# A change to a kernel

A Trainium2 kernel in Tile. Each change is traced through the code before it is run; then its result is given, and at the end why.

## The inputs

From the reference program:

~~~python
kernel_name = 'mk_adj_resnorm_d2_adj_512_ea45e1'
~~~

The reference program's inputs, by name, type and shape:

~~~text
x: float32 [3327, 512]
adj: float32 [3327, 3327]
L0_gnn_W: float32 [4, 512, 128]
L0_gnn_b: float32 [4, 128]
L0_gnn_a_self: float32 [4, 128]
L0_gnn_a_neigh: float32 [4, 128]
L1_gnn_W_sa: float32 [512, 512]
L1_gnn_a_sa: float32 [1, 1024]
L1_gnn_W_gcnb: float32 [512, 512]
L1_gnn_b_gcnb: float32 [512]
L1_gnn_Wa: float32 [1, 1024]
L1_gnn_ba: float32 [1]
L1_gnn_Wb: float32 [1, 1024]
L1_gnn_bb: float32 [1]
~~~

## The kernel

This version passes the check below. Parts that the changes do not touch are left out, as marked.

~~~python
from contextlib import ExitStack
import concourse.bass as bass
import concourse.tile as tile
from concourse import mybir
from concourse.masks import make_identity
from concourse._compat import with_exitstack
F32 = mybir.dt.float32
AF = mybir.ActivationFunctionType
ALU = mybir.AluOpType
AX = mybir.AxisListType
PSUM = bass.MemoryType.PSUM
P = 128
LN_EPS = 1e-5
I32 = mybir.dt.int32
BF16 = mybir.dt.bfloat16
BIG = 1e30
NEG = 1e10
NG = (12, 14)
S = 24
CAPS = (14, 12, 11, 10, 9, 9, 8, 8, 7, 6, 6, 5) + (14, 13, 11, 10, 10, 9, 9, 8, 8, 7, 7, 6, 5, 4)
STAIRS = (50, 30, 18, 11, 7, 5, 3, 2, 1, 1)
LW = 32
ND = 25
LEVELS = 4
U = 6
GB = 7
AT = 12
NCOL = 8
GRP = 4
CH = 512
def halves_of(nt):
    return [
        [m0 + 4 * c + s for s in range(4) for c in range(4) if m0 + 4 * c + s < m1] for m0, m1 in ((0, 16), (16, nt))
    ]
def pairs_of(nt):
    ms = sum(halves_of(nt), [])
    return list(zip(ms[::2], ms[1::2]))
def row_bcast(src, n, offset=0):
    return bass.AP(tensor=src.tensor, offset=src.offset + offset, ap=[[0, P], [1, n]])
def load_rows(nc, dst, src, rows):
    cut = rows - rows % 16
    if cut:
        nc.sync.dma_start(dst[:cut], src[:cut])
    if cut < rows:
        nc.sync.dma_start(dst[cut:rows], src[cut:rows])
def top8(nc, pool, dst, src, width, tag, i):
    for r in range(S // 8):
        nc.vector.max(dst[:, 8 * r : 8 * r + 8], src)
        if 8 * (r + 1) < S:
            rest = pool.tile([P, width], F32, tag=f"top{tag}", name=f"top{tag}{i}_{r}", bufs=2)
            nc.vector.match_replace(rest, dst[:, 8 * r : 8 * r + 8], src, 0.0)
            src = rest
# ... lines 53 to 77 left out
):
    nc = tc.nc
    N, F = out.shape
    NP = x.shape[0]
    H, FO = a_self.shape
    KT = F // P
    NT = NP // P
    assert len(CAPS) == NT == sum(NG) and NP == N + 1
    HC = F // 2 + H
    ROW = F + 2 * H
    chunks = list(range(0, NP, CH))
    T0 = (0, NG[0])
    B = len(STAIRS)
# ... lines 91 to 93 left out
    const = ctx.enter_context(tc.tile_pool(name="const", bufs=1))
    dram = ctx.enter_context(tc.tile_pool(name="dram", bufs=1, space=bass.MemoryType.DRAM))
    table0 = dram.tile([NP, ROW], F32, name="table0")
    table1 = dram.tile([NP, ROW], F32, name="table1")
    own1 = dram.tile([NG[1] * P, 2, ROW], F32, name="own1")
    lists0 = dram.tile([NG[0] * P, LW], I32, name="lists0")
    def scatter(group, dst, rows, src, last=None):
        put = nc.gpsimd.indirect_dma_start(
            out=dst, out_offset=bass.IndirectOffsetOnAxis(ap=rows, axis=0), in_=src, in_offset=None,
            bounds_check=last, oob_is_err=last is None,
        ).ins
        tc.declare_no_dep(put, group=group, reason="their rows are disjoint")
        tc.add_to_no_dep_group(group, put)
        nc.gpsimd.nop(nofuse=True)
    x1a = ctx.enter_context(tc.tile_pool(name="x1a", bufs=1))
    x1 = [x1a.tile([P, NG[0], ROW], F32, name="x1a"), None]
    srt = [const.tile([P, n, LW], I32, name=f"srt{i}") for i, n in enumerate(NG)]
    ident = const.tile([P, P], F32, name="ident")
    ones = const.tile([P, P], F32, name="ones")
    bias0 = const.tile([P, F], F32, name="bias0")
    bias_g = const.tile([P, F], F32, name="bias_g")
    bias8 = const.tile([P, NCOL], F32, name="bias8")
    ovf = const.tile([P, NT, 3], F32, name="ovf")
    v1 = const.tile([P, KT, NCOL], F32, name="v1")
    v1sum = const.tile([P, NCOL], F32, name="v1sum")
    selves = const.tile([P, NT], F32, name="selves")
    to_row = const.tile([P, P], F32, name="to_row")
    to_node = const.tile([P, P], F32, name="to_node")
    step_of = const.tile([P, B], F32, name="step_of")
    no_step = const.tile([P, B], F32, name="no_step")
    ids2 = [const.tile([P, 1], I32, name=f"ids2_{g}") for g in range(2)]
    es2 = [const.tile([P, H], F32, name=f"es2_{g}") for g in range(2)]
    def place(j):
        return (0, j) if j < NG[0] else (1, j - NG[0])
    def own(j):
        g, i = place(j)
        return srt[g][:, i, 0:1]
    def row1(j):
        g, i = place(j)
        return x1[g][:, i, :]
    def slots(j):
        return S + 1 if j in T0 else CAPS[j] + 1
    ls = ctx.enter_context(tc.tile_pool(name="ls", bufs=1, side="right"))
    p0 = tc.alloc_tile_pool(name="p0", bufs=1, side="right")
    psl = tc.alloc_tile_pool(name="psl", bufs=1, space=PSUM, side="right")
    pj = tc.alloc_tile_pool(name="pj", bufs=1, side="left")
    psf = tc.alloc_tile_pool(name="psf", bufs=2, space=PSUM, side="left")
    w0 = pj.tile([P, KT, 2, HC], F32, name="w0")
    nc.sync.dma_start(w0, W0)
    a_rows = []
    for s, a in enumerate((a_neigh, a_self)):
        a_row = pj.tile([P, F], F32, name=f"a_row{s}")
        nc.scalar.dma_start(a_row, row_bcast(a, F))
        a_rows.append(a_row)
    xcs = {}
    def load_x(i):
        if i < len(chunks):
            cw = min(CH, NP - chunks[i])
            xc = xcs[i] = pj.tile([P, KT, CH], F32, tag="xc", name=f"xc{i}", bufs=3)
            nc.sync.dma_start(xc[:, :, :cw], xB[i] if cw == CH else xL)
    halves = halves_of(NT)
    loaded = {}
    def load_adj(i):
        cw = min(CH, NP - chunks[i])
        for q, (a, b) in enumerate(pairs_of(NT)):
            at = p0.tile([P, 2, CH], F32, tag="at", name=f"at{i}_{a}", bufs=AT)
            nc.sync.dma_start(at[:, :, :cw], adjB[i, q] if cw == CH else adjL[q])
            ones_of = at.bitcast(BF16).rearrange("p t (n w) -> p t n w", w=2)[:, :, :cw, 1]
            loaded[i, a], loaded[i, b] = ones_of[:, 0], ones_of[:, 1]
    load_x(0)
    wsa0 = pj.tile([P, KT, F], F32, name="wsa0")
    nc.scalar.dma_start(wsa0, W_sa.rearrange("(k p) o -> p k o", p=P))
    asa_rows = []
    for s in range(2):
        a_row = pj.tile([P, F], F32, name=f"asa_row{s}")
        nc.scalar.dma_start(a_row, row_bcast(a_sa, F, s * F))
        asa_rows.append(a_row)
    load_x(1)
    for i in range(len(chunks)):
        load_adj(i)
        load_x(i + 2)
    nc.vector.memset(ones, 1.0)
    make_identity(nc, ident)
    pow2 = p0.tile([P, 4, 32], BF16, name="pow2")
    nc.gpsimd.memset(pow2, 0.0)
    pq = p0.tile([P, 8], I32, name="pq")
    nc.gpsimd.iota(pq, pattern=[[-16, 8]], base=0, channel_multiplier=1)
    inside = p0.tile([P, 8], F32, name="inside")
    nc.vector.tensor_scalar(inside, pq, 0, None, ALU.is_ge)
    upto = p0.tile([P, 8], F32, name="upto")
    nc.vector.tensor_scalar(upto, pq, 15, None, ALU.is_le)
    nc.vector.tensor_mul(inside, inside, upto)
    nc.vector.tensor_scalar(inside, inside, 256.0, None, ALU.mult)
    nc.vector.tensor_scalar(pq, pq, 127, None, ALU.add)
    nc.vector.tensor_scalar(pq, pq, 23, None, ALU.logical_shift_left)
    for s in range(4):
        nc.vector.tensor_mul(pow2[:, s, 8 * s : 8 * s + 8], inside, pq.bitcast(F32))
    less1 = p0.tile([P, P], BF16, name="less1")
    nc.vector.tensor_scalar(less1, ident, -1.0, None, ALU.mult)
    blk = p0.tile([P, 2], F32, name="blk")
    nc.gpsimd.iota(
        blk, pattern=[[P, 2]], base=0, channel_multiplier=1, allow_small_or_imprecise_dtypes=True
    )
    NM = max(NG)
    degs = p0.tile([P, ND, NM], F32, name="degs")
    nc.gpsimd.iota(
        degs, pattern=[[-1, ND], [0, NM]], base=ND - 1, channel_multiplier=0,
        allow_small_or_imprecise_dtypes=True,
    )
    before = p0.tile([P, P], F32, name="before")
    nc.gpsimd.memset(before, 1.0)
    nc.gpsimd.affine_select(
        before, before, pattern=[[1, P]], compare_op=ALU.is_gt, fill=0.0, base=0, channel_multiplier=-1
    )
    all1 = p0.tile([P, ND * NM], F32, name="all1")
    nc.gpsimd.memset(all1, 1.0)
    st0 = p0.tile([P, NG[0], LW], I32, name="st0")
    nc.gpsimd.memset(st0, 0)
    nc.gpsimd.iota(st0[:, :, 0], pattern=[[P, NG[0]]], base=0, channel_multiplier=1)
    nc.gpsimd.iota(st0[:, :, S + 1], pattern=[[P, NG[0]]], base=0, channel_multiplier=1)
    count = dict(channel_multiplier=1, allow_small_or_imprecise_dtypes=True)
    W1 = S + 2 + H
    st1 = ls.tile([P, NG[1], W1], F32, name="st1")
    nc.gpsimd.iota(st1[:, :, 0], pattern=[[P, NG[1]]], base=NG[0] * P, **count)
    nc.gpsimd.iota(st1[:, :, S + 1], pattern=[[P, NG[1]]], base=0, **count)
    ids_f = p0.tile([P, NT], F32, name="ids_f")
    nc.gpsimd.iota(ids_f, pattern=[[P, NT]], base=0, **count)
    count["channel_multiplier"] = 0
    columns = ls.tile([P, P], F32, name="columns")
    nc.gpsimd.iota(columns, pattern=[[1, P]], base=0, **count)
    tiles_ = ls.tile([P, NG[1], 1], F32, name="tiles_")
    nc.gpsimd.iota(tiles_[:, :, 0], pattern=[[1, NG[1]]], base=0, **count)
    def st(t):
        return (st0[:, t, :], st0[:, t, S + 2 : S + 2 + H].bitcast(F32)) if t < NG[0] else (
            st1[:, t - NG[0], :], st1[:, t - NG[0], S + 2 : S + 2 + H]
        )
    for s in range(2):
        for hh in range(2):
            prod = pj.tile([P, KT, 2, FO], F32, tag="prod", name=f"prod{s}_{hh}", bufs=4)
            (nc.vector, nc.gpsimd)[s].tensor_mul(
                prod,
                w0[:, :, hh, 0 : 2 * FO].rearrange("p k (h o) -> p k h o", h=2),
                a_rows[s][:, hh * 2 * FO : (hh + 1) * 2 * FO]
                .rearrange("p (k h o) -> p k h o", k=1, h=2)
                .to_broadcast([P, KT, 2, FO]),
            )
            nc.vector.tensor_reduce(w0[:, :, s, 2 * FO + 2 * hh : 2 * FO + 2 * hh + 2], prod, AX.X, ALU.add)
    zrow = pj.tile([1, ROW], F32, name="zrow")
    nc.gpsimd.memset(zrow, 0.0)
    nc.gpsimd.memset(zrow[:, F : F + 1], BIG)
    nc.gpsimd.dma_start(table1[N:NP, :], zrow)
    pad = p0.tile([P, 1], F32, name="pad")
    nc.gpsimd.memset(pad, 0.0)
    nc.gpsimd.affine_select(
# ... lines 248 to 261 left out
    for s in range(2):
        for k in range(KT):
            prod = pj.tile([P, F], F32, tag="prod1", name=f"sprod{s}_{k}", bufs=2)
# ... lines 265 to 268 left out
    in_step = p0.tile([P, P], F32, name="in_step")
# ... lines 270 to 282 left out
    deg = [p0.tile([P, n], F32, name=f"deg{i}") for i, n in enumerate(NG)]
    def features(t):
        i = t * P // CH
        xc = xcs[i]
        o = t * P - chunks[i]
        pf = psf.tile([P, 2, 512], F32, tag="pf", name=f"pf{t}")
        for k, hh in ((k, hh) for hh in range(2) for k in range(KT)):
            nc.tensor.matmul(
                pf[:, hh, :HC], xc[:, k, o : o + P], w0[:, k, hh, :], start=(k == 0), stop=(k == KT - 1)
            )
        row = pj.tile([P, ROW], F32, tag="row", name=f"row{t}", bufs=4)
        nc.scalar.copy(row[:, 0:F].rearrange("p (h o) -> p h o", h=2), pf[:, :, 0 : F // 2])
        nc.scalar.activation(
            row[:, F : F + H], pf[:, 0, F // 2 : HC], AF.Identity, bias=pad if t == NT - 1 else 0.0
        )
        nc.scalar.copy(row[:, F + H : ROW], ids_f[:, t : t + 1].to_broadcast([P, H]))
        nc.scalar.copy(st(t)[1], pf[:, 1, F // 2 : HC])
        nc.gpsimd.dma_start(table0[t * P : (t + 1) * P, :], row)
    widths = [32 * ((len(ms) + 3) // 4) for ms in halves]
    vs, pvs, ents, cands, codes_left = {}, {}, {}, {}, {}
    def span(i):
        t0 = chunks[i] // P
        return (t0, min(CH, NP - chunks[i]) // P, *place(t0))
    def make_codes(i):
        own0, nt = span(i)[:2]
        v = vs[i] = p0.tile([P, 2, CH], F32, tag="v", name=f"v{i}", bufs=2)
        for half, ms in enumerate(halves):
            pc = psl.tile([P, CH], F32, tag=f"pc{half}", name=f"pc{half}_{i}")
# ... lines 311 to 325 left out
    def turn_codes(i):
        for j in range(span(i)[1]):
            if j % 2 == 0:
                two = psl.tile([P, 2, 2 * P], F32, tag="pv", name=f"pv{i}_{j}", bufs=2)
            pv = pvs[i, j] = two[:, j % 2, :]
            for half, w in enumerate(widths):
                nc.tensor.transpose(
                    pv[:, half * P : half * P + w], vs[i][:w, half, j * P : (j + 1) * P], ident[:w, :w]
                )
    def top_codes(i):
        ent = ents[i] = p0.tile([P, 4, S], F32, tag="ent", name=f"ent{i}", bufs=2)
        for j in range(span(i)[1]):
            top8(nc, p0, ent[:, j, :], pvs[i, j][:, : P + widths[1]], P + widths[1], "v", f"{i}_{j}")
    def decode(i):
        _, nt, _, _ = span(i)
        ent = ents[i]
        bn = p0.tile([P, 4, S], I32, tag="bn", name=f"bn{i}")
        nc.vector.tensor_copy(bn[:, :nt], ent[:, :nt])
        nc.vector.tensor_scalar(bn[:, :nt], bn[:, :nt], 255, None, ALU.bitwise_and)
        code = codes_left[i] = p0.tile([P, 4, S], F32, tag="code", name=f"code{i}")
        nc.vector.tensor_sub(code[:, :nt], ent[:, :nt], bn[:, :nt])
        cand = cands[i] = p0.tile([P, 4, LEVELS, S], F32, tag="cand", name=f"cand{i}")
        bit = p0.tile([P, 4, S], F32, tag="bit", name=f"bit{i}")
# ... lines 349 to 353 left out
            nc.vector.tensor_sub(code[:, :nt], code[:, :nt], bit[:, :nt])
    def pick(i):
        t0, nt, g, l0 = span(i)
        nc.vector.tensor_reduce(ovf[:, t0 : t0 + nt, 0], codes_left[i][:, :nt], AX.X, ALU.max)
        nc.vector.tensor_scalar(ovf[:, t0 : t0 + nt, 1], ents[i][:, :nt, S - 1], -255.0, None, ALU.add)
        key = p0.tile([P, 4, S], F32, tag="key", name=f"key{i}")
        for j in range(nt):
            top8(nc, p0, key[:, j, :], cands[i][:, j].rearrange("p l s -> p (l s)"), LEVELS * S, "c", t0 + j)
        nc.vector.tensor_scalar(ovf[:, t0 : t0 + nt, 2], key[:, :nt, S - 1], -255.0, None, ALU.add)
        some = p0.tile([P, 4, S], F32, tag="some", name=f"some{i}")
        nc.vector.tensor_scalar(some[:, :nt], key[:, :nt], 255.5, None, ALU.is_gt)
        nc.vector.tensor_reduce(deg[g][:, l0 : l0 + nt], some[:, :nt], AX.X, ALU.add)
        low = p0.tile([P, 4, S], I32, tag="low", name=f"low{i}")
        nc.vector.tensor_copy(low[:, :nt], key[:, :nt])
        nc.vector.tensor_scalar(low[:, :nt], low[:, :nt], 255, 4, ALU.bitwise_and, ALU.logical_shift_left)
        nc.vector.tensor_scalar(
            key[:, :nt].bitcast(I32), key[:, :nt].bitcast(I32), 23, None, ALU.logical_shift_right
        )
        nc.vector.tensor_add(low[:, :nt], low[:, :nt], key[:, :nt].bitcast(I32))
        nc.vector.scalar_tensor_tensor(
            some[:, :nt], low[:, :nt], float(-135 - N), some[:, :nt], ALU.add, ALU.mult
        )
        nc.vector.tensor_scalar(
            (st0, st1)[g][:, l0 : l0 + nt, 1 : S + 1], some[:, :nt], float(N), None, ALU.add
        )
    hot = {}
    def rank_a(g):
        n = NG[g]
        oh = p0.tile([P, ND * NM], F32, tag="oh", name=f"oh{g}")[:, : ND * n]
        nc.vector.tensor_tensor(
            oh.rearrange("p (v t) -> p v t", v=ND), degs[:, :, :n],
            deg[g].rearrange("p (o t) -> p o t", o=1).to_broadcast([P, ND, n]), ALU.is_equal,
        )
        hot[g] = oh
    def rank_b(g):
        n = NG[g]
        w = ND * n
        oh = hot[g]
        tot = psl.tile([P, CH], F32, tag="pc0", name=f"tot{g}")
        nc.tensor.matmul(tot[:, :w], ones, oh, start=True, stop=True)
        pre = psl.tile([P, CH], F32, tag="pc1", name=f"pre{g}")
        nc.tensor.matmul(pre[:, :w], before, oh, start=True, stop=True)
        tots = p0.tile([P, ND * NM], F32, tag="tots", name=f"tots{g}")[:, :w]
        nc.vector.tensor_copy(tots, tot[:, :w])
        cum = p0.tile([P, ND * NM], F32, tag="cum", name=f"cum{g}")[:, :w]
        nc.vector.tensor_tensor_scan(cum, all1[:, :w], tots, 0.0, ALU.mult, ALU.add)
        nc.vector.tensor_sub(cum, cum, tots)
        nc.vector.tensor_add(cum, cum, pre[:, :w])
        nc.vector.tensor_mul(cum, cum, oh)
        rk = p0.tile([P, NM], F32, tag="rk", name=f"rk{g}")
        nc.vector.tensor_reduce(rk[:, :n], cum.rearrange("p (v t) -> p t v", v=ND), AX.X, ALU.add)
        ranki = p0.tile([P, NM], I32, tag="ranki", name=f"ranki{g}", bufs=2)
        nc.vector.tensor_copy(ranki[:, :n], rk[:, :n])
        ranks[g] = rk
        if g == 0:
            return ranki
        ti = p0.tile([P, NM], I32, name="ti")
        nc.vector.tensor_scalar(ti[:, :n], ranki[:, :n], 7, None, ALU.logical_shift_right)
        nc.vector.tensor_scalar(ranki[:, :n], ranki[:, :n], P - 1, None, ALU.bitwise_and)
        to = ls.tile([P, 2, NM], F32, name="to")
        nc.vector.tensor_copy(to[:, 0, :n], ti[:, :n])
        nc.vector.tensor_copy(to[:, 1, :n], ranki[:, :n])
        return to
    ranks = {}
    tasks = []
    def later(n):
        for task in tasks[:n]:
            task()
        del tasks[:n]
    def sort0(ranki):
        put = lambda t: scatter("lists0", lists0[:, :], ranki[:, t : t + 1], st(t)[0])
        tasks.extend(lambda t=t: put(t) for t in range(NG[0]))
        tasks.append(lambda: nc.gpsimd.dma_start(srt[0], lists0.rearrange("(t p) w -> p t w", p=P)))
        tasks.extend(lambda j=j: own_x(j) for j in range(NG[0]))
    in_place = []
    def sort1(to, t0, t1):
        n = NG[1]
        if t0 == 0:
            in_place.append(ps.tile([P, KT * P], F32, tag="pt", name="sorted1")[:, : n * W1])
        for t in range(t0, t1):
            row_is = ls.tile([P, P], F32, tag="row_is", name=f"row_is{t}", bufs=2)
            nc.vector.tensor_scalar(row_is, columns, to[:, 1, t : t + 1], None, ALU.is_equal)
            spread = ls.tile([P, n, W1], F32, tag="spread", name=f"spread{t}", bufs=2)
            nc.vector.scalar_tensor_tensor(
                spread, tiles_.to_broadcast([P, n, W1]), to[:, 0, t : t + 1],
                st1[:, t : t + 1, :].to_broadcast([P, n, W1]), ALU.is_equal, ALU.mult,
            )
            nc.tensor.matmul(
                in_place[0], row_is, spread.rearrange("p t w -> p (t w)"), start=(t == 0), stop=(t == n - 1)
            )
        if t1 == n:
            by_tile = in_place[0].rearrange("p (t w) -> p t w", t=n)
            nc.vector.tensor_copy(srt[1][:, :, : S + 2], by_tile[:, :, : S + 2])
            nc.vector.tensor_copy(srt[1][:, :, S + 2 : W1].bitcast(F32), by_tile[:, :, S + 2 :])
    def own_x(j):
        nc.gpsimd.indirect_dma_start(
            out=row1(j)[:, 0:F], out_offset=None, in_=x, in_offset=bass.IndirectOffsetOnAxis(ap=own(j), axis=0)
        )
    def covered():
        for g, n in enumerate(NG):
            past = over[:, T0[g] : T0[g] + n, :]
            nc.vector.scalar_tensor_tensor(past, srt[g][:, :, 1 : S + 1], N, past, ALU.is_lt, ALU.mult)
        bad = m0.tile([P, 4], F32, name="bad")
        nc.vector.tensor_reduce(bad[:, 0:1], ovf, AX.XY, ALU.max)
        nc.vector.tensor_scalar(bad[:, 0:1], bad[:, 0:1], 0.0, None, ALU.is_gt)
        nc.vector.tensor_reduce(bad[:, 1:2], over, AX.XY, ALU.max)
        nc.vector.tensor_scalar(selves, selves, 1.0, None, ALU.not_equal)
        nc.vector.tensor_reduce(bad[:, 2:3], selves, AX.X, ALU.max)
        nc.vector.tensor_reduce(bad[:, 3:4], bad[:, 0:3], AX.X, ALU.add)
        pb = psx.tile([P, B * H], F32, tag="pcol", name="pbad", bufs=2)
        nc.tensor.matmul(pb[:, 0:1], ones, bad[:, 3:4], start=True, stop=True)
        nc.vector.tensor_copy(flag, pb[0:1, 0:1])
    ts = iter(range(NT))
    def more(n):
        for _ in range(n):
            t = next(ts, None)
            if t is not None:
                features(t)
                later(3)
    def stairs_ready():
        both = psl.tile([P, 2, 2 * P], F32, tag="pv", name="stairs", bufs=2)
        nc.tensor.transpose(both[:, 0, :P], to_row, ident)
        nc.tensor.transpose(both[:, 1, :P], in_step, ident)
        nc.vector.tensor_copy(to_node, both[:, 0, :P])
        nc.vector.tensor_copy(step_of, both[:, 1, :B])
    def climb(g, pool, psum):
        of = pool.tile([P, B + H], F32, tag="of", name=f"of{g}")
        nc.vector.tensor_copy(of[:, :B], srt[g][:, 0, C0 + 1 : S + 1])
        nc.vector.tensor_copy(of[:, B:], srt[g][:, 0, S + 2 : S + 2 + H].bitcast(F32))
        nc.tensor.matmul(psum, to_row, of, start=True, stop=True)
        nc.vector.tensor_mul(of[:, :B], psum[:, :B], step_of)
        id_ = pool.tile([P, 1], F32, tag="id_", name=f"id_{g}")
        nc.vector.tensor_reduce(id_, of[:, :B], AX.X, ALU.add)
        nc.vector.tensor_copy(ids2[g], id_)
        nc.vector.tensor_copy(es2[g], psum[:, B:])
    NC0 = NG[0] * P // CH
    assert NG[0] * P % CH == 0
    more(3)
    stairs_ready()
    rankis = [None, None]
    for i in range(len(chunks)):
        make_codes(i)
        more(1)
        if i == NC0:
            rankis[0] = rank_b(0)
            sort0(rankis[0])
        turn_codes(i)
        if i == NC0 + 2:
            climb(0, p0, psl.tile([P, CH], F32, tag="pc1", name="climb0")[:, : B + H])
        top_codes(i)
        decode(i)
        pick(i)
        if i == NC0 - 1:
            rank_a(0)
        if i == NC0:
            with nc.allow_non_contiguous_dma(reason="a word of a row"):
                nc.scalar.dma_start(
                    table0[: NG[0] * P, F + H : F + H + 1].rearrange("(t p) w -> p t w", p=P),
                    ranks[0][:, : NG[0]].rearrange("p (t w) -> p t w", w=1),
                )
        more(4)
    later(len(tasks))
    rank_a(1)
    rankis[1] = rank_b(1)
    psf.release()
    pj.release()
    gp = ctx.enter_context(tc.tile_pool(name="gp", bufs=1))
    m0 = tc.alloc_tile_pool(name="m0", bufs=2, side="left")
    ps = ctx.enter_context(tc.tile_pool(name="ps", bufs=1, space=PSUM))
    def gather(table, j):
        g, i = place(j)
        ahead = 0 if table is table1 else 1 + g
        c = CAPS[j] + ahead
        more = j in T0
        n = (c + more + U - 1) // U
        w = (c + more + n - 1) // n
        got = []
        for q0 in range(0, c + more, w):
            m = min(w, c - q0)
            buf = gp.tile([P, U, ROW], F32, tag="g", name=f"g_{nc.next_id()}", bufs=GB)
            for q in range(q0, q0 + m):
                s = q - ahead + 1
                if ahead == 2 and q < 2:
                    if q == 0:
                        nc.gpsimd.indirect_dma_start(
                            out=buf[:, 0:2, :].rearrange("p t w -> p (t w)"), out_offset=None,
                            in_=own1.rearrange("n t w -> n (t w)"),
                            in_offset=bass.IndirectOffsetOnAxis(ap=srt[g][:, i, S + 1 : S + 2], axis=0),
                        )
                    continue
                nc.gpsimd.indirect_dma_start(
                    out=buf[:, q - q0, :], out_offset=None, in_=table[:, :],
                    in_offset=bass.IndirectOffsetOnAxis(ap=srt[g][:, i, s : s + 1], axis=0),
                )
            o = 1 if ahead == 2 and q0 == 0 else 0
            if m > o:
                got.append((q0 + o - ahead + 1, m - o, buf, o))
        if more:
            stair[j] = buf[:, m, :]
            nc.gpsimd.indirect_dma_start(
                out=stair[j], out_offset=None, in_=table[:, :],
                in_offset=bass.IndirectOffsetOnAxis(ap=ids2[g][:, 0:1], axis=0),
            )
        return got
    stair = {}
    def to_nodes(pool, psum, name, cols):
        n = cols.shape[1]
        spread = pool.tile([P, B, n], F32, tag=f"spread{n}", name=f"spread_{name}")
        nc.vector.tensor_tensor(
            spread, step_of.rearrange("p (b o) -> p b o", o=1).to_broadcast([P, B, n]),
            cols.rearrange("p (o n) -> p o n", o=1).to_broadcast([P, B, n]), ALU.mult,
        )
        out = psum[:, : B * n]
        nc.tensor.matmul(out, to_node, spread.rearrange("p b n -> p (b n)"), start=True, stop=True)
        return out.rearrange("p (b n) -> p b n", b=B)
    def to_rows(pool, psum, name, weights):
        n = weights.shape[2]
        out = psum[:, : B * n]
        nc.tensor.matmul(out, to_row, weights.rearrange("p b n -> p (b n)"), start=True, stop=True)
        own_step = pool.tile([P, B, n], F32, tag=f"own_step{n}", name=f"own_step_{name}")
        nc.vector.tensor_tensor(
            own_step, out.rearrange("p (b n) -> p b n", b=B),
            step_of.rearrange("p (b o) -> p b o", o=1).to_broadcast([P, B, n]), ALU.mult,
        )
        w2 = pool.tile([P, n], F32, tag=f"w2_{n}", name=f"w2_{name}")
        nc.vector.tensor_reduce(w2, own_step.rearrange("p b n -> p n b"), AX.X, ALU.add)
        return w2
    def stats(pool, y, mv):
        st6 = pool.tile([P, 6], F32, tag="st6", name=f"st6_{nc.next_id()}")
        nc.vector.bn_stats(st6, y)
        nc.vector.bn_aggr(mv, st6)
    def rsqrt(pool, mv, n, tag):
        v = pool.tile([P, GRP], F32, tag="rv", name=f"rv{tag}")[:, :n]
        r = pool.tile([P, GRP], F32, tag="rr", name=f"rr{tag}")[:, :n]
        t = pool.tile([P, GRP], F32, tag="rt", name=f"rt{tag}")[:, :n]
        d = pool.tile([P, GRP], F32, tag="rd", name=f"rd{tag}")[:, :n]
# ... lines 590 to 598 left out
    class Norm:
        def __init__(self, pool, tag, ends):
            self.pool, self.tag, self.ends = pool, tag, ends
            self.first, self.mv = 0, None
        def add(self, k, y):
            if self.mv is None:
                self.mv = self.pool.tile([P, GRP, 2], F32, tag="mv", name=f"mv{self.tag}{k}")
            stats(self.pool, y, self.mv[:, k - self.first, :])
            if k not in self.ends:
                return None
            n = k - self.first + 1
            done = (self.first, *rsqrt(self.pool, self.mv, n, f"{self.tag}{k}"))
            self.first, self.mv = k + 1, None
            return done
    first = list(range(NG[0]))
    second = list(range(NG[0], NT))
    order0 = first[-2:][::-1] + first[:-2] + second[-3:-2]
    few, many = second[-2:-1] + second[-4:6:-1], second[:7]
    while few or many:
        order0 += many[:1] + few[:1]
        few, many = few[1:], many[1:]
    order0 += second[-1:]
    assert sorted(order0) == list(range(NT))
    got, ws, accs, ws2 = {}, {}, {}, {}
    def weigh_a(j):
        c = slots(j)
        g, i = place(j)
        w = ws[j] = m0.tile([P, S + 1, H], F32, tag="w", name=f"w{j}", bufs=3)
# ... lines 627 to 629 left out
        if j in T0:
            logit = m0.tile([P, H], F32, tag="logit", name=f"logit{j}")
            nc.vector.tensor_add(logit, stair[j][:, F : F + H], es2[g])
            small = psx.tile([P, B * H], F32, tag="pcol", name=f"to_nodes{j}", bufs=2)
# ... lines 634 to 638 left out
        mx = m0.tile([P, 1, H], F32, tag="mx", name=f"mx{j}")
# ... lines 640 to 643 left out
            a = max(s0, 1)
            nc.scalar.copy(srt[g][:, i, a : s0 + n], buf[:, o + a - s0 : o + n, F + H])
        if j in T0:
            nc.scalar.copy(ids2[g], stair[j][:, F + H : F + H + 1])
    def weigh_b(j):
        c, w = slots(j), ws[j]
        den = m0.tile([P, 1, H], F32, tag="den", name=f"den{j}")
        nc.vector.tensor_reduce(den[:, 0, :], w[:, :c].rearrange("p s h -> p h s"), AX.X, ALU.add)
        nc.vector.reciprocal(den, den)
        nc.vector.tensor_mul(w[:, :c], w[:, :c], den.to_broadcast([P, c, H]))
        if j in T0:
            small = psx.tile([P, B * H], F32, tag="pcol", name=f"to_rows{j}", bufs=2)
            ws2[j] = to_rows(m0, small, f"n{j}", w[:, C0 + 1 :, :])
    def attend(j, lean):
        w = ws[j]
        acc = accs[j] = ps.tile([P, F], F32, tag="acc", name=f"acc{j}", bufs=2)
        if not lean:
            nc.tensor.matmul(acc, ident, bias0, start=True, stop=False)
        for s0, n, buf, o in got[j]:
            for s in range(s0, s0 + n):
                gv = buf[:, o + s - s0, 0:F].rearrange("p (h o) -> p h o", h=H)
                if s % 3 == 2:
                    for h in range(H):
                        nc.scalar.activation(gv[:, h, :], gv[:, h, :], AF.Copy, scale=w[:, s, h : h + 1])
                else:
                    nc.vector.tensor_tensor(
                        gv, gv, w[:, s, :].rearrange("p (h o) -> p h o", o=1).to_broadcast([P, H, FO]), ALU.mult
                    )
                row = buf[:, o + s - s0, 0:F]
                if lean and s == 0:
                    nc.vector.tensor_add(row, row, bias0)
                    row0 = row
                    continue
                if lean and s == 1:
                    nc.vector.tensor_add(row, row, row0)
                nc.tensor.matmul(
                    acc, ident, row, start=(lean and s == 1), stop=(s == CAPS[j] and j not in T0)
                )
        if j in T0:
            gv = stair[j][:, 0:F].rearrange("p (h o) -> p h o", h=H)
            nc.vector.tensor_tensor(
                gv, gv, ws2[j].rearrange("p (h o) -> p h o", o=1).to_broadcast([P, H, FO]), ALU.mult
            )
            nc.tensor.matmul(acc, to_node, stair[j][:, 0:F], start=False, stop=True)
    turned = {}
    def columns1(j):
        pt = turned[j] = psx.tile([P, KT, P], F32, tag="pt", name=f"x1t{j}", bufs=2)
        for k in range(KT):
            nc.tensor.transpose(pt[:, k, :], row1(j)[:, k * P : (k + 1) * P], ident)
    def columns2(j):
        xt1 = m0.tile([P, KT, P], F32, tag="xt1", name=f"xt1_{j}")
        nc.scalar.copy(xt1, turned[j])
        pcol = psx.tile([P, B * H], F32, tag="pcol", name=f"pcol{j}", bufs=2)[:, :NCOL]
        for k in range(KT):
            nc.tensor.matmul(pcol, xt1[:, k, :], v1[:, k, :], start=(k == 0), stop=(k == KT - 1))
        turned[j] = pcol
    def columns3(j):
        nc.vector.tensor_copy(row1(j)[:, F : F + NCOL], turned[j])
    def publish(j, scale, shift):
        row = row1(j)[:, 0:F]
        nc.scalar.activation(row, row, AF.Identity, scale=scale, bias=shift)
        col = row1(j)[:, F : F + NCOL]
        t = m0.tile([P, NCOL], F32, tag="shifted", name=f"shifted{j}")
        nc.vector.scalar_tensor_tensor(t, v1sum, shift, bias8, ALU.mult, ALU.add)
        nc.vector.scalar_tensor_tensor(col, col, scale, t, ALU.mult, ALU.add)
        if j < NG[0]:
            put = nc.sync.dma_start(table1[j * P : (j + 1) * P, :], row1(j)).ins
            tc.add_to_no_dep_group("table1", put)
        else:
            scatter("table1", table1[:, :], own(j), row1(j), N - 1)
    AHEAD = 3
    for i in range(AHEAD):
        got[order0[i]] = gather(table0, order0[i])
    nc.sync.dma_start(own1[:, 0, :], xo)
    nc.sync.dma_start(own1[:, 1, :], table0[NG[0] * P : NP, :])
    psl.release()
    p0.release()
    x1b = ctx.enter_context(tc.tile_pool(name="x1b", bufs=1, side="right"))
    x1[1] = x1b.tile([P, NG[1], ROW], F32, name="x1b")
    over = x1b.tile([P, NT, S], F32, name="over")
    psx = tc.alloc_tile_pool(name="psx", bufs=1, space=PSUM, side="right")
    psum = psx.tile([P, B * H], F32, tag="pcol", name="pv1sum", bufs=2)[:, :NCOL]
    for k in range(KT):
        nc.tensor.matmul(psum, ones, v1[:, k, :], start=(k == 0), stop=(k == KT - 1))
    nc.vector.tensor_copy(v1sum, psum)
    norm = Norm(m0, "n0", {3, 7, 11, 15, 19, 22, 24, 25})
    weigh_a(order0[0])
    weigh_b(order0[0])
    ready = [[], []]
    for i in range(NT + 3):
        if i + AHEAD < NT:
            j = order0[i + AHEAD]
            got[j] = gather(table0, j)
        for args in ready[0]:
            publish(*args)
        ready = [ready[1], []]
        if 2 <= i < NT + 2:
            columns2(order0[i - 2])
        if i < NT:
            attend(order0[i], i >= 3)
        if 0 < i <= NT:
            j = order0[i - 1]
            y = row1(j)[:, 0:F]
            xj = y if j < NG[0] else got[j][0][2][:, 0, 0:F]
            nc.vector.scalar_tensor_tensor(y, accs[j], 0.0, xj, ALU.max, ALU.add)
            columns1(j)
            done = norm.add(i - 1, y)
            if done:
                k0, scale, shift = done
                ready[1] = [
                    (order0[k], scale[:, k - k0 : k - k0 + 1], shift[:, k - k0 : k - k0 + 1]) for k in range(k0, i)
                ]
        if 2 <= i < NT + 2:
            columns3(order0[i - 2])
        if 0 < i <= 7:
            sort1(rankis[1], 2 * i - 2, 2 * i)
        if i == 8:
            climb(1, m0, psx.tile([P, B * H], F32, tag="pcol", name="climb1", bufs=2)[:, : B + H])
        if i == NG[0]:
            nc.vector.memset(over, 0.0)
            for j, c in enumerate(CAPS):
                if j in T0:
                    nc.vector.tensor_scalar(over[:, j, c:S], no_step, 0.0, None, ALU.is_lt)
                else:
                    nc.vector.memset(over[:, j, c:S], 1.0)
        if i + 1 < NT:
            weigh_a(order0[i + 1])
            weigh_b(order0[i + 1])
    covered()
    psx.release()
    m0.release()
    w1 = ctx.enter_context(tc.tile_pool(name="w1", bufs=1, side="right"))
    m1 = ctx.enter_context(tc.tile_pool(name="m1", bufs=2))
    ps1 = ctx.enter_context(tc.tile_pool(name="ps1", bufs=1, space=PSUM, side="right"))
    wsa = w1.tile([P, KT, F], F32, name="wsa")
    nc.sync.dma_start(wsa, W_sa.rearrange("(k p) o -> p k o", p=P))
    wg = w1.tile([P, KT, F], F32, name="wg")
    nc.sync.dma_start(wg, W_g.rearrange("(k p) o -> p k o", p=P))
    by_len = sorted(range(NT), key=lambda j: CAPS[j])
    order, last, mid = by_len[2:7], by_len[:2][::-1], by_len[7:]
    half = len(mid) // 2
    short, long = mid[:half], mid[half:][::-1]
    long = [long[k] for k in (2, 0, 3, 1)] + long[4:]
    while short or long:
        order += long[:1] + short[:1]
        short, long = short[1:], long[1:]
    order += last
    ew, gates, sums, plain, proj, zs, stair_sum = {}, {}, {}, {}, {}, {}, {}
    def own_score(j):
        ew[j] = m1.tile([P, S + 1], F32, tag="e", name=f"e{j}", bufs=3)
        nc.scalar.copy(ew[j][:, 0:1], row1(j)[:, F + 6 : F + 7])
    def weights_a(j):
        c = slots(j)
        e = ew[j]
        gate = gates[j] = m1.tile([P, 12], F32, tag="gate", name=f"gate{j}", bufs=5)
        if j in T0:
            small = ps1.tile([P, B * H], F32, tag="small", name=f"to_nodes1_{j}")
# ... lines 801 to 823 left out
    def weights_b(j):
        c, e, gate = slots(j), ew[j], gates[j]
        nc.vector.tensor_scalar(gate[:, 2:3], gate[:, 2:3], 1e-5, None, ALU.add)
        nc.vector.tensor_scalar(gate[:, 0:2], gate[:, 0:2], 0.5, 0.5, ALU.mult, ALU.add)
        nc.vector.reciprocal(gate[:, 2:3], gate[:, 2:3])
        nc.vector.tensor_scalar(e[:, :c], e[:, :c], gate[:, 2:3], gate[:, 0:1], ALU.mult, ALU.mult)
        if j in T0:
            small = ps1.tile([P, B * H], F32, tag="small", name=f"to_rows1_{j}")
            ws2[j] = to_rows(m1, small, f"l1_{j}", e[:, C0 + 1 :].rearrange("p (b o) -> p b o", o=1))
    def paired(j):
        left = 4 + (CAPS[j] >= 13)
        got_ = set()
        for s0, n, g, _ in got[j]:
            for i in range(0, n - 1, 2):
                if left:
                    got_.add(s0 + i)
                    left -= 1
        return got_
    def scaled_first(j):
        sw = sums[j] = m1.tile([P, F], F32, tag="sw", name=f"sw{j}")
        nc.scalar.activation(sw, row1(j)[:, 0:F], AF.Copy, scale=ew[j][:, 0:1])
        if j in T0:
            scaled = m1.tile([P, F], F32, tag="scaled", name=f"scaled{j}", bufs=1)
            nc.scalar.activation(scaled, stair[j][:, 0:F], AF.Copy, scale=ws2[j])
            stair_sum[j] = ps1.tile([P, F], F32, tag="stair", name=f"stair_sum{j}")
            nc.tensor.matmul(stair_sum[j], to_node, scaled, start=True, stop=True)
# ... lines 850 to 862 left out
    def plain_sum(j, sums_of_two):
# ... lines 864 to 873 left out
        if not sums_of_two:
            plain[j] = ps.tile([P, F], F32, tag="acc", name=f"acc1_{j}", bufs=2)
        rows = double if sums_of_two else single
        for i, (to, row) in enumerate(rows):
# ... lines 878 to 881 left out
    def turn(j, half):
        src = sums[j] if half == 0 else zs[j, "sp"]
        pt = (ps, ps1)[half].tile([P, KT, P], F32, tag="pt", name=f"pt{half}_{j}")
        for k in range(KT):
            nc.tensor.transpose(pt[:, k, :], src[:, k * P : (k + 1) * P], ident)
        sT = zs[j, half] = m1.tile([P, KT, P], F32, tag=f"sT{half}", name=f"sT{half}_{j}")
        nc.scalar.copy(sT, pt)
    def project(j, half):
        sT, wt = zs[j, half], (wsa, wg)[half]
        if half == 0:
            proj[j] = ps1.tile([P, F], F32, tag="po", name=f"po{j}", bufs=2)
        for k in range(KT):
            nc.tensor.matmul(proj[j], sT[:, k, :], wt[:, k, :], start=(half + k == 0), stop=(half + k == KT))
    ends = {3, 7, 11, 15, 19, 22, 24, 25}
    norm = Norm(m1, "n1", ends)
    at_ = lambda i: order[i] if 0 <= i < NT else None
    for i in range(3):
        got[at_(i)] = gather(table1, at_(i))
# ... lines 900 to 904 left out
    for i in range(NT + 3):
# ... lines 906 to 910 left out
        if jp is not None:
            sp = zs[jp, "sp"] = m1.tile([P, F], F32, tag="sp", name=f"sp{jp}")
# ... lines 913 to 918 left out
        if jpp is not None:
            za = zs[jpp] = m1.tile([P, F], F32, tag="za", name=f"za{jpp}", bufs=GRP + 3)
# ... lines 921 to 970 left out
):
    nc = tc.nc
    N, F = x.shape
    H, _, FO = W0.shape
    KT = F // P
    NT = (N + P - 1) // P
    NFULL = N // P
    def rows(t):
        return min(P, N - t * P)
    def load_adjT(dst, t0, g, n0, nw):
        if rows(t0 + g - 1) == P:
            nc.sync.dma_start(
                dst[:, :g, :nw],
                adjT[t0 * P : (t0 + g) * P, n0 : n0 + nw].rearrange("(t p) n -> p t n", p=P),
            )
        else:
            assert g == 1
            load_rows(nc, dst[:, 0, :nw], adjT[t0 * P : N, n0 : n0 + nw], N - t0 * P)
    def groups(g):
        full = [(t, min(g, NFULL - t)) for t in range(0, NFULL, g)]
        return full + ([(NFULL, 1)] if NFULL < NT else [])
    const = ctx.enter_context(tc.tile_pool(name="const", bufs=1))
    ident = const.tile([P, P], F32, name="ident")
    make_identity(nc, ident)
    ones = const.tile([P, 32], F32, name="ones")
    nc.vector.memset(ones, 1.0)
    eps = const.tile([P, 1], F32, name="eps")
    nc.vector.memset(eps, LN_EPS)
    nbig = const.tile([P, 1], F32, name="nbig")
    nc.vector.memset(nbig, -BIG)
    bias0 = const.tile([P, F], F32, name="bias0")
    nc.sync.dma_start(bias0, row_bcast(b0, F))
    bias_g = const.tile([P, F], F32, name="bias_g")
    nc.sync.dma_start(bias_g, row_bcast(b_g, F))
    bias_ab = const.tile([P, 2], F32, name="bias_ab")
    nc.sync.dma_start(bias_ab[:, 0:1], row_bcast(ba, 1))
    nc.sync.dma_start(bias_ab[:, 1:2], row_bcast(bb, 1))
    ecol = const.tile([P, NT, 2 * H], F32, name="ecol")
    nc.vector.memset(ecol, 0.0)
    en02 = const.tile([P, NT, H], F32, name="en02")
    rcol = const.tile([P, NT, 2, H], F32, name="rcol")
    x1_pool = ctx.enter_context(tc.tile_pool(name="x1", bufs=1))
    x1 = x1_pool.tile([P, NT, F], F32, name="x1")
    def transpose_bcast(dst, col, nr):
        nc.tensor.transpose(dst, col.to_broadcast([nr, P]), ident[:nr, :nr])
    def normalise(pool, t0, tiles, stats):
        nt = len(tiles)
        rstd = pool.tile([P, 4], F32, tag="rstd", name=f"rstd{t0}")
# ... lines 1019 to 1032 left out
    with tc.tile_pool(name="feats", bufs=1) as feats_pool:
        feats = feats_pool.tile([P, NT, F], F32, name="feats")
        with tc.tile_pool(name="p0", bufs=1) as p0, tc.tile_pool(name="p0s", bufs=2) as p0s, tc.tile_pool(
            name="p0ps", bufs=2, space=PSUM
        ) as ps0:
            w0 = p0.tile([P, KT, H, FO], F32, name="w0")
            for h in range(H):
                nc.sync.dma_start(w0[:, :, h, :], W0[h].rearrange("(k p) o -> p k o", p=P))
            v0 = p0.tile([P, KT, 2 * H], F32, name="v0")
            for s, a in enumerate((a_self, a_neigh)):
                a_row = p0s.tile([P, F], F32, tag="a_row", name=f"a_row{s}")
                nc.sync.dma_start(a_row, row_bcast(a, F))
                for k in range(KT):
                    prod = p0s.tile([P, H, FO], F32, tag="prod", name=f"prod{s}_{k}")
                    nc.vector.tensor_mul(prod, w0[:, k], a_row.rearrange("p (h o) -> p h o", h=H))
                    nc.vector.tensor_reduce(v0[:, k, s * H : (s + 1) * H], prod, AX.X, ALU.add)
            enrow = p0.tile([P, H, N], F32, name="enrow")
            CH = 2 * P
            for c0 in range(0, N, CH):
                cw = min(CH, N - c0)
                xc = p0s.tile([P, KT, CH], F32, tag="xc", name=f"xc{c0}")
                nc.sync.dma_start(xc[:, :, :cw], xT[:, c0 : c0 + cw].rearrange("(k p) n -> p k n", p=P))
                for t in range(c0 // P, (c0 + cw + P - 1) // P):
                    r, o = rows(t), t * P - c0
                    pe = ps0.tile([P, 2 * H], F32, tag="pe", name=f"pe{t}")
                    pf = ps0.tile([P, F], F32, tag="pf", name=f"pf{t}")
# ... lines 1059 to 1066 left out
                    pr = ps0.tile([P, H, P], F32, tag="pr", name=f"pr{t}")
# ... lines 1068 to 1071 left out
            mx = p0.tile([P, NT, H, NC3], F32, name="mx")
            nc.vector.memset(mx, 0.0)
            MC = (N + NC3 - 1) // NC3
            for t in range(NT):
                r = rows(t)
                for c in range(NC3):
                    m0, mw = c * MC, min(MC, N - c * MC)
                    ar = p0s.tile([P, MC], F32, tag="ar", name=f"ar{t}_{c}", bufs=3)
                    load_rows(nc, ar[:, :mw], adj[t * P : t * P + r, m0 : m0 + mw], r)
                    nc.scalar.activation(ar[:r, :mw], ar[:r, :mw], AF.Identity, bias=nbig[:r], scale=BIG)
                    for h in range(H):
                        junk = p0s.tile([P, MC], F32, tag="junk", name=f"junk{t}_{c}_{h}", bufs=1)
# ... lines 1084 to 1088 left out
            cmax = p0.tile([P, NT, H], F32, name="cmax")
# ... lines 1090 to 1096 left out
        NB, G = 512, 4
        with tc.tile_pool(name="m0", bufs=2) as m0p, tc.tile_pool(name="m0o", bufs=1, space=PSUM) as pso, tc.tile_pool(
            name="m0t", bufs=2, space=PSUM
        ) as pst:
            for n0 in range(0, N, NB):
                nw = min(NB, N - n0)
                tiles = list(range(n0 // P, (n0 + nw + P - 1) // P))
                rr = m0p.tile([P, 2, H, NB], F32, tag="rr", name=f"rr{n0}")
                for j, t in enumerate(tiles):
                    r = rows(t)
                    for s in range(2):
                        pt = pst.tile([P, H, P], F32, tag="pt", name=f"prr{t}_{s}")
# ... lines 1109 to 1111 left out
                po = [pso.tile([P, NB], F32, tag=f"po{h}", name=f"po{h}_{n0}") for h in range(H)]
                psum_e = pso.tile([P, NB], F32, tag="pse", name=f"pse_{n0}")
                for t0, g in groups(G):
                    mb = m0p.tile([P, G, NB], F32, tag="mb", name=f"mb{n0}_{t0}")
# ... lines 1116 to 1118 left out
                    for t in range(t0, t0 + g):
                        r = rows(t)
                        e = m0p.tile([P, H, NB], F32, tag="e", name=f"e{n0}_{t}", bufs=3)
# ... lines 1122 to 1144 left out
                oT = m0p.tile([P, H, NB], F32, tag="oT", name=f"oT{n0}", bufs=1)
                sT = m0p.tile([P, NB], F32, tag="sT", name=f"sT{n0}", bufs=1)
# ... lines 1147 to 1149 left out
                stats = m0p.tile([P, 4, 2], F32, tag="stats", name=f"stats{n0}")
                for j, t in enumerate(tiles):
                    r = rows(t)
                    xt = m0p.tile([P, F], F32, tag="xt", name=f"xt{t}")
                    load_rows(nc, xt, x[t * P : t * P + r, :], r)
                    pt = pst.tile([P, H, P], F32, tag="pt", name=f"po_t{t}")
                    for h in range(H):
                        nc.tensor.transpose(pt[:r, h, :], oT[:, h, j * P : j * P + r], ident)
                    pd = pst.tile([P, H, 32], F32, tag="pd", name=f"pd{t}", bufs=1)
                    nc.tensor.transpose(pd[:r].rearrange("p h q -> p (h q)"), sT[:, j * P : j * P + r], ident)
                    rden = m0p.tile([P, H, 1], F32, tag="rden", name=f"rden{t}")
# ... lines 1161 to 1167 left out
                    st6 = m0p.tile([P, 6], F32, tag="st6", name=f"st6_{t}")
# ... lines 1169 to 1171 left out
    hg = ctx.enter_context(tc.tile_pool(name="hg", bufs=1))
    hf = hg.tile([P, NT, F], F32, name="hf")
    gf = hg.tile([P, NT, F], F32, name="gf")
    NCOL = 6
    pc = hg.tile([P, NT, NCOL], F32, name="pc")
    nc.vector.memset(pc, 0.0)
    scol = hg.tile([P, NT, 4], F32, name="scol")
    gbias = hg.tile([P, NT, 2], F32, name="gbias")
    with tc.tile_pool(name="p1", bufs=1) as p1, tc.tile_pool(name="p1s", bufs=2) as p1s, tc.tile_pool(
        name="p1ps", bufs=2, space=PSUM
    ) as ps1:
        wsa = p1.tile([P, KT, F], F32, name="wsa")
        nc.sync.dma_start(wsa, W_sa.rearrange("(k p) o -> p k o", p=P))
        wg = p1.tile([P, KT, F], F32, name="wg")
        nc.sync.dma_start(wg, W_g.rearrange("(k p) o -> p k o", p=P))
        v1 = p1.tile([P, KT, NCOL], F32, name="v1")
        for s in range(2):
            a_row = p1s.tile([P, F], F32, tag="a_row", name=f"asa_row{s}")
            nc.sync.dma_start(a_row, row_bcast(a_sa, F, s * F))
            for k in range(KT):
                prod = p1s.tile([P, F], F32, tag="prod", name=f"sprod{s}_{k}")
# ... lines 1193 to 1199 left out
        for t in range(NT):
            r = rows(t)
            pt = ps1.tile([P, KT, P], F32, tag="pt", name=f"x1t{t}")
            for k in range(KT):
                nc.tensor.transpose(pt[:, k, :r], x1[:r, t, k * P : (k + 1) * P], ident[:r, :r])
            xt1 = p1s.tile([P, KT, P], F32, tag="xt1", name=f"xt1_{t}")
            nc.scalar.copy(xt1[:, :, :r], pt[:, :, :r])
            pcol = ps1.tile([P, NCOL], F32, tag="pcol", name=f"pcol{t}")
            ph = ps1.tile([P, F], F32, tag="ph", name=f"ph{t}")
            pg = ps1.tile([P, F], F32, tag="pg", name=f"pg{t}")
# ... lines 1210 to 1221 left out
    NJ, G = 3, 4
    NB = NJ * P
    with tc.tile_pool(name="m1", bufs=2) as m1p, tc.tile_pool(name="m1o", bufs=1, space=PSUM) as pso, tc.tile_pool(
        name="m1t", bufs=2, space=PSUM
    ) as pst:
        for n0 in range(0, N, NB):
            nw = min(NB, N - n0)
            tiles = list(range(n0 // P, (n0 + nw + P - 1) // P))
            srow = m1p.tile([P, 2, NB], F32, tag="srow", name=f"srow{n0}")
            for j, t in enumerate(tiles):
                r = rows(t)
                pt = pst.tile([P, 2, P], F32, tag="pt", name=f"psr{t}")
# ... lines 1234 to 1236 left out
            acc = m1p.tile([P, 3, NB], F32, tag="acc", name=f"acc{n0}", bufs=1)
            nc.gpsimd.memset(acc, 0.0)
            pa = [pso.tile([P, F], F32, tag=f"pa{j}", name=f"pa{j}_{n0}") for j in range(len(tiles))]
            pb = [pso.tile([P, F], F32, tag=f"pb{j}", name=f"pb{j}_{n0}") for j in range(len(tiles))]
            for t0, g in groups(G):
                at = m1p.tile([P, G, NB], F32, tag="at", name=f"at{n0}_{t0}")
                load_adjT(at, t0, g, n0, nw)
                for t in range(t0, t0 + g):
                    r = rows(t)
                    a = at[:r, t - t0, :nw]
                    e = m1p.tile([P, NB], F32, tag="e", name=f"e1_{n0}_{t}", bufs=3)
                    mb = m1p.tile([P, NB], F32, tag="mb", name=f"mb1_{n0}_{t}")
# ... lines 1249 to 1266 left out
            stats = m1p.tile([P, 4, 2], F32, tag="stats", name=f"stats1_{n0}")
            for j, t in enumerate(tiles):
                r = rows(t)
                pd = pst.tile([P, 3], F32, tag="pt", name=f"pd1_{t}")
# ... lines 1271 to 1274 left out
                gate = m1p.tile([P, 4], F32, tag="gate", name=f"gate{t}")
# ... lines 1276 to 1282 left out
                za = m1p.tile([P, F], F32, tag="za", name=f"za{t}")
                zb = m1p.tile([P, F], F32, tag="zb", name=f"zb{t}")
# ... lines 1285 to 1290 left out
                st6 = m1p.tile([P, 6], F32, tag="st6", name=f"st6b_{t}")
# ... lines 1292 to 1297 left out
def gat_then_gated_gnn(tc, x, xT, xB, xL, adj, adjT, adjB, adjL, diag, xo, W0, W0B, b0, a_self, a_neigh, *rest):
    N = adj.shape[0]
    with tc.tile_pool(name="flag", bufs=1) as pool:
        flag = pool.tile([1, 1], I32, name="flag")
        sparse_pass(tc, flag, x, xB, xL, adjB, adjL, diag, xo, W0B, b0, a_self, a_neigh, *rest)
        with tc.If(tc.nc.values_load(flag[0:1, 0:1]) > 0):
            dense_pass(tc, x[:N], xT, adj, adjT, W0, b0, a_self, a_neigh, *rest)
def laid_out(x, adj, W0):
    import numpy as np
    F = x.shape[1]
    pad = -x.shape[0] % P
    xp = np.pad(x, [(0, pad), (0, 0)])
    NP = xp.shape[0]
# ... lines 1311 to 1314 left out
    H, _, FO = W0.shape
# ... lines 1316 to 1330 left out
_INS = {
# ... lines 1332 to 1343 left out
def kernel(**inputs):
# ... lines 1345 to 1351 left out
    for name, a in laid.items():
        a = np.ascontiguousarray(a)
        arrays[f"in_{name}"] = a
        args[name] = nc.dram_tensor(f"in_{name}", a.shape, mybir.dt.from_np(a.dtype), kind="ExternalInput").ap()
    shape = np.asarray(inputs["x"]).shape
    out = nc.dram_tensor("out_0", shape, F32, kind="ExternalOutput").ap()
# ... lines 1358 to 1361 left out
~~~

## The check

Each version is built for the chip and then run in the instruction-level simulator with its race detector on. The run must end, and the outputs must be finite and agree with the reference within bounds. A version can fail by a data race, a semaphore race, a deadlock, NaN or inf, wrong values, a read of memory that it has not written, or a refusal by the build. The simulator fills memory that was never written with NaN and refuses most reads of bytes that still belong to an earlier tile. Tile gives a tile its slot at its first write; tiles of one tag take their slots in the order in which the code first writes them, while other ready work may be reordered; a deadlock over slots is found when the kernel is built.

## Change 1, to the kernel above

~~~diff
--- before.py
+++ after.py
@@ -171,7 +171,10 @@
     load_x(1)
     for i in range(len(chunks)):
         load_adj(i)
-        load_x(i + 2)
+        if i < 3:
+            load_x(i + 2)
+        if i >= 2:
+            load_x(i + 3)
     nc.vector.memset(ones, 1.0)
     make_identity(nc, ident)
     pow2 = p0.tile([P, 4, 32], BF16, name="pow2")
@@ -424,7 +427,6 @@
         put = lambda t: scatter("lists0", lists0[:, :], ranki[:, t : t + 1], st(t)[0])
         tasks.extend(lambda t=t: put(t) for t in range(NG[0]))
         tasks.append(lambda: nc.gpsimd.dma_start(srt[0], lists0.rearrange("(t p) w -> p t w", p=P)))
-        tasks.extend(lambda j=j: own_x(j) for j in range(NG[0]))
     in_place = []
     def sort1(to, t0, t1):
         n = NG[1]
@@ -488,7 +490,7 @@
         nc.vector.tensor_copy(es2[g], psum[:, B:])
     NC0 = NG[0] * P // CH
     assert NG[0] * P % CH == 0
-    more(3)
+    more(6)
     stairs_ready()
     rankis = [None, None]
     for i in range(len(chunks)):
@@ -714,6 +716,8 @@
     AHEAD = 3
     for i in range(AHEAD):
         got[order0[i]] = gather(table0, order0[i])
+    for j in order0[: NG[0]]:
+        own_x(j)
     nc.sync.dma_start(own1[:, 0, :], xo)
     nc.sync.dma_start(own1[:, 1, :], table0[NG[0] * P : NP, :])
     psl.release()
~~~

### Trace

1. Hunk by hunk.
 - Hunk 1 changes when `load_x` is called: tag "xc" (pj, 3 slots), SP queue, interleaved with the "at" loads (12 slots).
 - Hunk 2 drops the twelve `own_x` tasks queued by `sort0`.
 - Hunk 3 makes `more(3)` into `more(6)`: earlier `features(t)`, and with it a different moment for each `later(3)`.
 - Hunk 4 issues `own_x(j)` for `order0[:12]` after the first three gathers; it writes `x1[0]` through `own(j)`.

2. Load set. NT = 26, so NP = 3328 and `chunks` has 7 entries, the last 256 wide. Before the loop: 0 and 1. i=0 loads 2; i=1 loads 3; i=2 loads 4 (from `i < 3`) and 5; i=3 loads 6; i=4 asks for 7, which `if i < len(chunks)` rejects. Every chunk is loaded once, in ascending order, so `xcs[0..6]` all exist.

3. Features per trip. `more(6)` gives t=0..5. i=0: t6, then 7..10. i=1: t11, then 12..15. i=2: t16, then 17..20. i=3: t21, then 22..25. From i=4 the iterator is empty.

4. Can the slots block, taking SP in code order as the worst case? `load_adj` writes 13 tiles per chunk into 12 slots, so the last tile of chunk i needs the first tile of chunk i freed by `make_codes(i)`.
 - Before `make_codes(0)`, PE does t0..5, which need xc0 and xc1; both precede adj 0.
 - Before `make_codes(1)`: t up to 10, xc2, queued after adj 0.
 - Before `make_codes(2)`: t up to 15, xc3, queued after adj 1; its slot frees after t3.
 - Before `make_codes(3)`: t up to 20, xc4 and xc5, both queued after adj 2; slots free after t7 and t11.
 - Before `make_codes(4)`: t up to 25, xc6, queued after adj 3; slot frees after t15.
 No cycle appears; the extra early load at i=2 is what t20 needs.

5. Does `later` still empty the task list in time? `NC0` = 12·128/512 = 3. At i=3 the order is `make_codes`, `more(1)` (t21, with `tasks` still empty), then `sort0`. After hunk 2 it queues 12 scatters `put(t)` and then one `nc.gpsimd.dma_start(srt[0], lists0...)`: 13 tasks.
 `later(3)` stands under `if t is not None`. The remaining features are t22, 23, 24, 25, all in the `more(4)` at the end of i=3. Four calls of three tasks make 12: exactly the scatters. The load of `srt[0]` stays queued as task 13.

6. When does task 13 run? At i=4, `more(1)` and `more(4)` draw None and call nothing. At i=5 `more(1)` again draws None. Then `if i == NC0 + 2:` calls `climb(0, ...)`, whose first lines are `nc.vector.tensor_copy(of[:, :B], srt[g][:, 0, C0 + 1 : S + 1])` and a copy of `srt[g][:, 0, S + 2 : S + 2 + H]`. The leftover task is only issued by `later(len(tasks))` after the whole loop, past i=6.

7. Could another line write `srt[0]` first? Printed writers are task 13 for group 0, `sort1` for `srt[1]`, and the later `nc.scalar.copy(srt[g]...)` in `weigh_a`, well after. The tile is allocated in `const` with no memset shown. Lines 311 to 325 of `make_codes` are left out and are not guessed at.
 Before the change: `more(3)` left t23 for the first `more(1)` of i=4; t19..22 drained the 12 scatters, and t23's `later(3)` issued the `srt[0]` load one trip before `climb`. So the three extra early features removed precisely that call.

8. Would dependency tracking reorder the load ahead? The copy is traced before the DMA, so the tracked relation is write-after-read: the DMA waits for the copy. The DVE copy therefore reads `srt[0]` bytes nobody has written, on every schedule. What follows would be NaN or garbage in `of`, then the matmul, `ids2[0]` and `es2[0]`, but the read itself comes first.

9. Hunk 4. `order0` begins `first[-2:][::-1] + first[:-2]`, so its first 12 entries are tiles 0..11 and `place(j)` gives group 0, with `x1[0]` already allocated. `own(j)` reads `srt[0][:, i, 0:1]`, written by then by `later(len(tasks))`. `attend` and the residual read `row1(j)` from i=1, later in code order. This place closes.

10. Weighing. Slots and loads hold, and the moved `own_x` holds. The certain fault is `climb(0)` at i=5 reading `srt[0]` before its only initial load is issued after the loop. A build that rejects an unwritten tile is a lesser possibility; NaN downstream would come after the read. The forecast is a read of never-written memory.

Verdict before the run: it reads memory that it has not written, or goes out of bounds (chance of passing: 4 in 100).

### Result

The version read memory that it had not written, or went out of bounds.

~~~text
RuntimeError: Attempt to read data for sbuf tensor srt0_74 (id: 8) accessed memory that's uninitialized
~~~

## Trying a fix

Steps 5 to 8 hold: `srt0_74` is the tile `srt[0]`, read by `climb(0)` while task 13 is still queued. A repair must issue that load before i=5. Moving `later(3)` outside the `if` restores the drain at i=4 and keeps `more(6)`.

~~~diff
--- before.py
+++ after.py
@@ -472,5 +472,5 @@
             if t is not None:
                 features(t)
-                later(3)
+            later(3)
     def stairs_ready():
         both = psl.tile([P, 2, 2 * P], F32, tag="pv", name="stairs", bufs=2)
~~~

At i=3 the four calls in `more(4)` take the 12 scatters; at i=4 `more(1)` draws None yet calls `later(3)`, which issues the `srt[0]` load before `climb(0)` is traced at i=5. Calls on an empty list do nothing, and no tile is added. The first three gathers take 2 + 2 + 3 buffers, the 7 of `GB`, so the `own_x` calls behind them do not wait on slots. What remains is a fault that the early stop hid, in the later loads or the moved gathers. Chance of passing: 88 in 100.

The patched version passed the check.

The run confirms that draining without a feature cures the read; the patched version was not run on a chip. The patch writes no wait of its own: the load is now traced ahead of the copies in `climb(0)`, so Tile makes them wait for it. It gives up no part of the change; no hunk was tested alone. The printed code shows no second place to mend.

"A repair must issue that load before i=5" is too strict: any point ahead of `climb(0)` within i=5 serves too. The count "2 + 2 + 3 buffers" is also wrong: `order0` begins 11, 10, 0, and tile 11 has `CAPS[11]` = 5, so its c = 6 fits one buffer. The three gathers take 1 + 2 + 3 = 6 of the 7 buffers of `GB`, and the conclusion about slots stands.

## Why change 1 failed

Here the read needs an earlier write of the same bytes: this comes from the message, the order from the code. Tile's tracking keeps a copy traced first ahead of the load. Before the change, a feature left over for the start of trip 4 protected these lines. A chip would be harmed too (not run): leftover bytes become `ids2[0]`, a gather index, and `es2[0]`.

The trace in hindsight. The forecast was right, by the true cause. Steps 5 and 6 decided it. The recount of features (t5, t10, t15, t20, t25 as last per stage), chunk loads and slots agrees.

Step 9 is false where it says "`attend` and the residual read `row1(j)` from i=1": `attend` reads `got[j]`, `ws`, `bias0` and `stair`, not `row1`; the residual and `columns1` read it.

Step 7 noted the left-out lines of `make_codes` without resting on them. The result settles the doubt in step 10 whether the build would object first: the error is a read of data. The slot argument of step 4 agrees with the run getting past the build, and the patched version's pass agrees with steps 4 and 9 on the loads and on the order of the moved `own_x`.

To carry over. When a change moves loop work earlier or alters a task list drained by that work, count the drain calls left after the list is filled, and check that the task which writes a buffer is issued before its first reader.
